# First full version of the DLRM tower: hand-synchronised two-chunk-deep pipeline of lookup, Gram products and MLP over five engines

A Trainium2 kernel in raw Bass, reviewed for correctness before it was run.

## The reference

~~~python
import numpy as np
import jax
import jax.numpy as jnp
def _softmax(x, axis=-1):
    return jax.nn.softmax(x, axis=axis)
def _gelu(x):
    return jax.nn.gelu(x, approximate=True)
def _silu(x):
    return jax.nn.silu(x)
def _sigmoid(x):
    return jax.nn.sigmoid(x)
def _layernorm(x, axis=-1, eps=1e-05):
    m = jnp.mean(x, axis=axis, keepdims=True)
    v = jnp.var(x, axis=axis, keepdims=True)
    return (x - m) / jnp.sqrt(v + eps)
def _scatter_add(tgt, idx, src, axis=0):
    return tgt.at[idx].add(src)
def _segment_sum(src, seg, n):
    return jax.ops.segment_sum(src, seg, n)
kernel_name = 'mk_dlrm_tower_d1_rec_r8_4ed4d6'
def setup_inputs(seed: int=0):
    np.random.seed(seed)
    _w = jnp.asarray
    def _rec_inputs():
        import jax
        import jax.numpy as jnp
        _tk = jax.random.key(seed)
        ids = jnp.stack([jax.random.randint(jax.random.fold_in(_tk, 200 + f), (2048,), 0, v, jnp.int32) for f, v in enumerate([12500, 1000, 1250, 1000, 1000, 1000, 1000, 12500, 12500, 125000, 1000, 1250, 1000, 12500, 1000, 1250, 1000, 1000, 12500, 12500, 1000, 12500, 12500, 1000, 1250, 1000])], axis=1)
        tbl_0 = 0.05 * jax.random.normal(jax.random.fold_in(_tk, 500 + 0), (12500, 128), jnp.float32)
        tbl_1 = 0.05 * jax.random.normal(jax.random.fold_in(_tk, 500 + 1), (1000, 128), jnp.float32)
        tbl_2 = 0.05 * jax.random.normal(jax.random.fold_in(_tk, 500 + 2), (1250, 128), jnp.float32)
        tbl_3 = 0.05 * jax.random.normal(jax.random.fold_in(_tk, 500 + 3), (1000, 128), jnp.float32)
        tbl_4 = 0.05 * jax.random.normal(jax.random.fold_in(_tk, 500 + 4), (1000, 128), jnp.float32)
        tbl_5 = 0.05 * jax.random.normal(jax.random.fold_in(_tk, 500 + 5), (1000, 128), jnp.float32)
        tbl_6 = 0.05 * jax.random.normal(jax.random.fold_in(_tk, 500 + 6), (1000, 128), jnp.float32)
        tbl_7 = 0.05 * jax.random.normal(jax.random.fold_in(_tk, 500 + 7), (12500, 128), jnp.float32)
        tbl_8 = 0.05 * jax.random.normal(jax.random.fold_in(_tk, 500 + 8), (12500, 128), jnp.float32)
        tbl_9 = 0.05 * jax.random.normal(jax.random.fold_in(_tk, 500 + 9), (125000, 128), jnp.float32)
        tbl_10 = 0.05 * jax.random.normal(jax.random.fold_in(_tk, 500 + 10), (1000, 128), jnp.float32)
        tbl_11 = 0.05 * jax.random.normal(jax.random.fold_in(_tk, 500 + 11), (1250, 128), jnp.float32)
        tbl_12 = 0.05 * jax.random.normal(jax.random.fold_in(_tk, 500 + 12), (1000, 128), jnp.float32)
        tbl_13 = 0.05 * jax.random.normal(jax.random.fold_in(_tk, 500 + 13), (12500, 128), jnp.float32)
        tbl_14 = 0.05 * jax.random.normal(jax.random.fold_in(_tk, 500 + 14), (1000, 128), jnp.float32)
        tbl_15 = 0.05 * jax.random.normal(jax.random.fold_in(_tk, 500 + 15), (1250, 128), jnp.float32)
        tbl_16 = 0.05 * jax.random.normal(jax.random.fold_in(_tk, 500 + 16), (1000, 128), jnp.float32)
        tbl_17 = 0.05 * jax.random.normal(jax.random.fold_in(_tk, 500 + 17), (1000, 128), jnp.float32)
        tbl_18 = 0.05 * jax.random.normal(jax.random.fold_in(_tk, 500 + 18), (12500, 128), jnp.float32)
        tbl_19 = 0.05 * jax.random.normal(jax.random.fold_in(_tk, 500 + 19), (12500, 128), jnp.float32)
        tbl_20 = 0.05 * jax.random.normal(jax.random.fold_in(_tk, 500 + 20), (1000, 128), jnp.float32)
        tbl_21 = 0.05 * jax.random.normal(jax.random.fold_in(_tk, 500 + 21), (12500, 128), jnp.float32)
        tbl_22 = 0.05 * jax.random.normal(jax.random.fold_in(_tk, 500 + 22), (12500, 128), jnp.float32)
        tbl_23 = 0.05 * jax.random.normal(jax.random.fold_in(_tk, 500 + 23), (1000, 128), jnp.float32)
        tbl_24 = 0.05 * jax.random.normal(jax.random.fold_in(_tk, 500 + 24), (1250, 128), jnp.float32)
        tbl_25 = 0.05 * jax.random.normal(jax.random.fold_in(_tk, 500 + 25), (1000, 128), jnp.float32)
        _rk = jax.random.fold_in(_tk, 7)
        r_dense_features = -0.000520686 + 1.00062 * jax.random.normal(jax.random.fold_in(_rk, 101), (2048, 128), jnp.float32)
        W_top1 = 0.0405887 * jax.random.normal(jax.random.fold_in(_tk, 801), (607, 512), jnp.float32)
        W_top2 = 0.0441942 * jax.random.normal(jax.random.fold_in(_tk, 802), (512, 256), jnp.float32)
        W_top3 = 0.0625 * jax.random.normal(jax.random.fold_in(_tk, 803), (256, 1), jnp.float32)
        b_top1 = jnp.zeros((512,), jnp.float32)
        b_top2 = jnp.zeros((256,), jnp.float32)
        return (r_dense_features, ids, tbl_0, tbl_1, tbl_2, tbl_3, tbl_4, tbl_5, tbl_6, tbl_7, tbl_8, tbl_9, tbl_10, tbl_11, tbl_12, tbl_13, tbl_14, tbl_15, tbl_16, tbl_17, tbl_18, tbl_19, tbl_20, tbl_21, tbl_22, tbl_23, tbl_24, tbl_25, W_top1, b_top1, W_top2, b_top2, W_top3)
    r_dense_features, ids, tbl_0, tbl_1, tbl_2, tbl_3, tbl_4, tbl_5, tbl_6, tbl_7, tbl_8, tbl_9, tbl_10, tbl_11, tbl_12, tbl_13, tbl_14, tbl_15, tbl_16, tbl_17, tbl_18, tbl_19, tbl_20, tbl_21, tbl_22, tbl_23, tbl_24, tbl_25, W_top1, b_top1, W_top2, b_top2, W_top3 = _rec_inputs()
    def _L0_rec_setup():
        import jax, jax.numpy as jnp
        import numpy as np
        B, F, D = (2048, 26, 128)
        key = jax.random.key(seed)
        k1, k2 = jax.random.split(key)
        dense_features = jax.random.normal(k1, (B, D), dtype=jnp.float32)
        sparse_values = jax.random.normal(k2, (B, F, D), dtype=jnp.float32)
        return {'dense_features': dense_features, 'sparse_values': sparse_values}
    _L0_rec_all = _L0_rec_setup()
    _L0_rec_in = {k: v for k, v in _L0_rec_all.items() if k in ()}
    del _L0_rec_all
    return {'r_dense_features': r_dense_features, 'ids': ids, 'tbl_0': tbl_0, 'tbl_1': tbl_1, 'tbl_2': tbl_2, 'tbl_3': tbl_3, 'tbl_4': tbl_4, 'tbl_5': tbl_5, 'tbl_6': tbl_6, 'tbl_7': tbl_7, 'tbl_8': tbl_8, 'tbl_9': tbl_9, 'tbl_10': tbl_10, 'tbl_11': tbl_11, 'tbl_12': tbl_12, 'tbl_13': tbl_13, 'tbl_14': tbl_14, 'tbl_15': tbl_15, 'tbl_16': tbl_16, 'tbl_17': tbl_17, 'tbl_18': tbl_18, 'tbl_19': tbl_19, 'tbl_20': tbl_20, 'tbl_21': tbl_21, 'tbl_22': tbl_22, 'tbl_23': tbl_23, 'tbl_24': tbl_24, 'tbl_25': tbl_25, 'W_top1': W_top1, 'b_top1': b_top1, 'W_top2': W_top2, 'b_top2': b_top2, 'W_top3': W_top3}
def reference(r_dense_features, ids, tbl_0, tbl_1, tbl_2, tbl_3, tbl_4, tbl_5, tbl_6, tbl_7, tbl_8, tbl_9, tbl_10, tbl_11, tbl_12, tbl_13, tbl_14, tbl_15, tbl_16, tbl_17, tbl_18, tbl_19, tbl_20, tbl_21, tbl_22, tbl_23, tbl_24, tbl_25, W_top1, b_top1, W_top2, b_top2, W_top3):
    import jax
    import jax.numpy as jnp
    def _L0_rec_ref(dense_features, sparse_values):
        import jax, jax.numpy as jnp
        import numpy as np
        B, F, D = (2048, 26, 128)
        sd = jnp.einsum('bfd,bd->bf', sparse_values, dense_features)
        ss = jnp.einsum('bfd,bgd->bfg', sparse_values, sparse_values)
        iu, ju = jnp.triu_indices(F, k=1)
        pairs = ss[:, iu, ju]
        return jnp.concatenate([dense_features, sd, pairs], axis=1)
    e = jnp.stack([tbl_0[ids[:, 0]], tbl_1[ids[:, 1]], tbl_2[ids[:, 2]], tbl_3[ids[:, 3]], tbl_4[ids[:, 4]], tbl_5[ids[:, 5]], tbl_6[ids[:, 6]], tbl_7[ids[:, 7]], tbl_8[ids[:, 8]], tbl_9[ids[:, 9]], tbl_10[ids[:, 10]], tbl_11[ids[:, 11]], tbl_12[ids[:, 12]], tbl_13[ids[:, 13]], tbl_14[ids[:, 14]], tbl_15[ids[:, 15]], tbl_16[ids[:, 16]], tbl_17[ids[:, 17]], tbl_18[ids[:, 18]], tbl_19[ids[:, 19]], tbl_20[ids[:, 20]], tbl_21[ids[:, 21]], tbl_22[ids[:, 22]], tbl_23[ids[:, 23]], tbl_24[ids[:, 24]], tbl_25[ids[:, 25]]], axis=1)
    z = _L0_rec_ref(r_dense_features, e)
    z = z.reshape(z.shape[0], -1)
    h = jnp.concatenate([z, r_dense_features], axis=1)
    h = jnp.maximum(h @ W_top1 + b_top1, 0.0)
    h = jnp.maximum(h @ W_top2 + b_top2, 0.0)
    y = h @ W_top3
    return y
_drawn_inputs = setup_inputs
def setup_inputs(seed=0):
    import zlib
    import numpy as np
    out = dict(_drawn_inputs(seed))
    spreads = {'b_top1': (0.0, 0.1), 'b_top2': (0.0, 0.1)}
    factors = {}
    for name, (base, spread) in spreads.items():
        noise = np.random.default_rng([zlib.crc32(name.encode()), seed]).standard_normal(out[name].shape)
        drawn = base * np.exp(spread * noise) if base else spread * noise
        out[name] = jnp.asarray(drawn.astype(out[name].dtype))
    for name, factor in factors.items():
        out[name] = (out[name] * factor).astype(out[name].dtype)
    return out
~~~

## The kernel

A first version; none has passed the check yet.

The kernel computes the whole tower in one pass over eight chunks of 256 samples. Six small tables stay in SBUF as float32r high and low parts and are looked up by one-hot matmuls; the other twenty features are gathered by indirect DMA and transposed on the PE. While chunk p is looked up, the Gram products of chunk p-1 and the pair extraction and MLP of chunk p-2 run in the same sixteen steps. Each PSUM bank pair and SBUF ring is guarded by counting semaphores, and the two dense blocks of `W_top1` are folded into one.

~~~python
from contextlib import ExitStack
import concourse.bass as bass
from concourse import mybir
B, F, D = 2048, 26, 128
H1, H2 = 512, 256
NPAIR = F * (F - 1) // 2
ONE_HOT = (1, 3, 4, 5, 6, 10)
ROWS = 1000
GATHERED = tuple(f for f in range(F) if f not in ONE_HOT)
NO, NG = len(ONE_HOT), len(GATHERED)
CH = 256
NCH = B // CH
TILES = CH // 128
GROUPS = CH // 4
FW = F + 1
KT = 8
KP = ROWS // KT
SPLIT = KP // 16 * 16
OH_SLOTS = NO // 2
TR_SLOTS = NG // 2
SLOTS = OH_SLOTS + TR_SLOTS
OH_AT = tuple(1 + 4 * i for i in range(OH_SLOTS))
TR_AT = tuple(j for j in range(SLOTS) if j not in OH_AT)
STEPS = 16
OH_RING = 2
G_BANKS = 4
G_GROUPS = GROUPS // G_BANKS
A_BANKS = -(-F // 4)
Z_TILES = ((0, 128), (128, 128), (256, F + NPAIR - 256))
A_USES = A_BANKS + len(Z_TILES)
Z_STEP = A_BANKS + 1
L1_STEP = Z_STEP + len(Z_TILES)
L2_STEP = L1_STEP + 3
M_USES = 4
def pair_offset(i):
    return F + i * (F - 1) - i * (i - 1) // 2
def wait(eng, sem, value):
    if not isinstance(value, int) or value > 0:
        eng.wait_ge(sem, value)
def dlrm_tower(nc, dense_t, ids_gather, ids_one_hot, tables, w1, b1, w2, b2, w3, out):
    f32, f32r, i32 = mybir.dt.float32, mybir.dt.float32r, mybir.dt.int32
    ALU, ACT = mybir.AluOpType, mybir.ActivationFunctionType
    ctx = ExitStack()
    with ctx:
        def sb(name, shape, dt=f32):
            return ctx.enter_context(nc.sbuf_tensor(name, shape, dt))
        def banks(name, n):
            return [ctx.enter_context(nc.psum_tensor(f"{name}{i}", [128, 512], f32)) for i in range(n)]
        def sem(name):
            return ctx.enter_context(nc.semaphore(name))
        ident = sb("ident", [128, 128])
        first_row = sb("first_row", [128, 1])
        table = sb("table", [128, KT, D])
        table_hi = sb("table_hi", [128, NO, KT, D], f32r)
        table_lo = sb("table_lo", [128, NO, KT, D], f32r)
        idx = [sb(f"idx{i}", [128, TILES * NG], i32) for i in range(2)]
        rows = sb("rows", [128, TR_SLOTS, 2, TILES, D])
        idb = [sb(f"idb{i}", [128, NO, CH], i32) for i in range(2)]
        one_hot = [sb(f"one_hot{i}", [128, KT, CH], f32r) for i in range(OH_RING)]
        xt = sb("xt", [128, B])
        et = [sb(f"et{i}", [128, CH * FW + 32 - FW]) for i in range(2)]
        gram = [sb(f"gram{i}", [128, GROUPS * F]) for i in range(2)]
        z = sb("z", [128, 4, F + NPAIR])
        zt = sb("zt", [128, len(Z_TILES), CH])
        h1 = sb("h1", [128, H1 // 128, CH])
        h2 = sb("h2", [128, H2 // 128, CH])
        y = [sb(f"y{i}", [1, CH]) for i in range(2)]
        w1x = sb("w1x", [128, H1])
        w1x2 = sb("w1x2", [128, H1])
        w1z = sb("w1z", [128, len(Z_TILES), H1])
        w2s = sb("w2s", [128, H1 // 128, H2])
        w3s = sb("w3s", [128, H2 // 128])
        b1s = sb("b1s", [128, H1 // 128])
        b2s = sb("b2s", [128, H2 // 128])
        et_ps = banks("et_ps", 2)
        g_ps = banks("g_ps", 2)
        a_ps = banks("a_ps", 2)
        m_ps = banks("m_ps", 2)
        idx_in = [sem(f"idx_in{i}") for i in range(2)]
        idb_in = [sem(f"idb_in{i}") for i in range(2)]
        table_in = sem("table_in")
        xt_in = sem("xt_in")
        w_in = sem("w_in")
        consts = sem("consts")
        table_split = sem("table_split")
        table_read = sem("table_read")
        w_ready = sem("w_ready")
        rows_in = [sem(f"rows_in{j}") for j in range(TR_SLOTS)]
        rows_used = sem("rows_used")
        oh_ready = sem("oh_ready")
        oh_used = sem("oh_used")
        et_done = sem("et_done")
        et_copied = sem("et_copied")
        xt_copied = sem("xt_copied")
        g_done = sem("g_done")
        g_copied = sem("g_copied")
        a_done = sem("a_done")
        a_copied = sem("a_copied")
        m_done = sem("m_done")
        m_copied = sem("m_copied")
        y_out = [sem(f"y_out{i}") for i in range(2)]
        block = ctx.enter_context(nc.Block())
        def phases(eng, phase):
            for p in range(2):
                phase(p, p)
            with eng.Fori(1, NCH // 2) as pair:
                phase(2 * pair, 0)
                phase(2 * pair + 1, 1)
            for p in range(NCH, NCH + 2):
                phase(p, p % 2)
        def lookup(p):
            return not isinstance(p, int) or p < NCH
        def grams(p):
            return not isinstance(p, int) or 1 <= p <= NCH
        def mlp(p):
            return not isinstance(p, int) or p >= 2
        @block.sync
        def _(sp):
            def load_ids(p, par):
                wait(sp, rows_used, (p - 1) * TR_SLOTS)
                sp.dma_start(idx[par][:, :], ids_gather[bass.ds(p, 1), :, :].rearrange("a p n -> (a p) n"))\
                    .then_inc(idx_in[par], 16)
                wait(sp, oh_ready, (p - 1) * NO)
                sp.dma_start(idb[par][:, :, :],
                             ids_one_hot[bass.ds(p, 1), :, :].broadcast_to([128, NO, CH]))\
                    .then_inc(idb_in[par], 16)
            def store(p, par):
                wait(sp, m_copied, (p + 1) * M_USES)
                sp.dma_start(out[bass.ds(p, 1), :], y[par][:, :]).then_inc(y_out[par], 16)
            load_ids(0, 0)
            load_ids(1, 1)
            for n, f in enumerate(ONE_HOT):
                wait(sp, table_read, 2 * n)
                src = tables[f].rearrange("(p k) d -> p k d", k=KT)
                sp.dma_start(table[0:SPLIT, :, :], src[0:SPLIT]).then_inc(table_in, 16)
                sp.dma_start(table[SPLIT:KP, :, :], src[SPLIT:KP]).then_inc(table_in, 16)
            with sp.Fori(1, NCH // 2) as pair:
                load_ids(2 * pair, 0)
                load_ids(2 * pair + 1, 1)
                store(2 * pair - 2, 0)
                store(2 * pair - 1, 1)
            for p in range(NCH - 2, NCH):
                store(p, p % 2)
            for par in range(2):
                sp.wait_ge(y_out[par], 16 * NCH // 2)
        @block.gpsimd
        def _(pool):
            nc.gpsimd.memset(ident[:, :], 0.0).then_inc(consts, 1)
            nc.gpsimd.iota(first_row[:, :], [[0, 1]], base=0, channel_multiplier=KT,
                           allow_small_or_imprecise_dtypes=True).then_inc(consts, 1)
            for t in et:
                nc.gpsimd.memset(t[:, CH * FW:], 0.0).then_inc(consts, 1)
            pool.wait_ge(consts, 4)
            nc.gpsimd.affine_select(out=ident[:, :], in_=ident[:, :], compare_op=ALU.not_equal, fill=1.0,
                                    base=0, pattern=[[-1, 128]], channel_multiplier=1).then_inc(consts, 1)
            def gathers(p, par):
                wait(pool, idx_in[par], (p - par) * 8 + 16)
                for j in range(TR_SLOTS):
                    wait(pool, rows_used, (p - 1) * TR_SLOTS + j + 1)
                    for n in range(2):
                        for t in range(TILES):
                            k = 2 * j + n
                            i = t * NG + k
                            nc.gpsimd.indirect_dma_start(
                                out=rows[:, j, n, t, :], out_offset=None, in_=tables[GATHERED[k]],
                                in_offset=bass.IndirectOffsetOnAxis(idx[par][:, i:i + 1], 0))\
                                .then_inc(rows_in[j], 16)
            gathers(0, 0)
            gathers(1, 1)
            with pool.Fori(1, NCH // 2) as pair:
                gathers(2 * pair, 0)
                gathers(2 * pair + 1, 1)
        @block.scalar
        def _(act):
            act.dma_start(xt[:, :], dense_t).then_inc(xt_in, 16)
            act.dma_start(w1x[:, :], w1[0:D, :]).then_inc(w_in, 16)
            act.dma_start(w1x2[:, :], w1[D + F + NPAIR:, :]).then_inc(w_in, 16)
            for k, (at, n) in enumerate(Z_TILES):
                act.dma_start(w1z[0:n, k, :], w1[D + at:D + at + n, :]).then_inc(w_in, 16)
            act.dma_start(w2s[:, :, :], w2.rearrange("(k p) n -> p k n", p=128)).then_inc(w_in, 16)
            act.dma_start(w3s[:, :], w3).then_inc(w_in, 16)
            act.dma_start(b1s[:, :], b1).then_inc(w_in, 16)
            act.dma_start(b2s[:, :], b2).then_inc(w_in, 16)
            act.wait_ge(xt_in, 16)
            act.wait_ge(w_in, 16 * 9)
            def phase(p, par):
                if lookup(p):
                    wait(act, g_done, (p - 1) * G_BANKS)
                    e3 = et[par][:, 0:CH * FW].rearrange("d (b f) -> d b f", f=FW)
                    nc.scalar.copy(e3[:, :, F], xt[:, bass.ds(p * CH, CH)]).then_inc(xt_copied, 1)
                for s in range(STEPS):
                    if grams(p) and s % 4 == 3:
                        bank = s // 4
                        wait(act, g_done, (p - 1) * G_BANKS + bank + 1)
                        if bank == 0:
                            wait(act, a_done, (p - 2) * A_USES)
                        n = G_GROUPS * F
                        nc.scalar.copy(gram[1 - par][:, bank * n:(bank + 1) * n], g_ps[bank % 2][:, 0:n])\
                            .then_inc(g_copied, 1)
                    if mlp(p):
                        m0 = (p - 2) * M_USES
                        if s in (L1_STEP, L1_STEP + 1):
                            u = s - L1_STEP
                            wait(act, m_done, m0 + u + 1)
                            for n in range(2):
                                m = 2 * u + n
                                last = nc.scalar.activation(h1[:, m, :], m_ps[u][:, n * CH:(n + 1) * CH], ACT.Relu,
                                                            bias=b1s[:, m:m + 1])
                            last.then_inc(m_copied, 1)
                        if s == L2_STEP:
                            wait(act, m_done, m0 + 3)
                            for m in range(2):
                                last = nc.scalar.activation(h2[:, m, :], m_ps[0][:, m * CH:(m + 1) * CH], ACT.Relu,
                                                            bias=b2s[:, m:m + 1])
                            last.then_inc(m_copied, 1)
                    if lookup(p) and s < SLOTS:
                        wait(act, et_done, p * SLOTS + s + 1)
                        fs = [GATHERED[2 * TR_AT.index(s) + n] if s in TR_AT else ONE_HOT[2 * OH_AT.index(s) + n]
                              for n in range(2)]
                        dst = e3[:, :, fs[0]:fs[1] + 1:fs[1] - fs[0]].rearrange("d b f -> d f b")
                        src = et_ps[(par * SLOTS + s) % 2][:, :].rearrange("d (f b) -> d f b", f=2)
                        nc.scalar.copy(dst, src).then_inc(et_copied, 1)
                if mlp(p):
                    wait(act, m_done, (p - 2) * M_USES + 4)
                    wait(act, y_out[par], (p - 2 - par) * 8)
                    nc.scalar.copy(y[par][:, :], m_ps[1][0:1, 0:CH]).then_inc(m_copied, 1)
            phases(act, phase)
        @block.vector
        def _(dve):
            dve.wait_ge(w_in, 16 * 9)
            nc.vector.tensor_tensor(w1x[:, :], w1x[:, :], w1x2[:, :], ALU.add).then_inc(w_ready, 1)
            for n in range(NO):
                dve.wait_ge(table_in, 32 * (n + 1))
                nc.vector.tensor_copy(table_hi[0:KP, n], table[0:KP]).then_inc(table_read, 1)
                dve.wait_ge(table_read, 2 * n + 1)
                nc.vector.tensor_tensor(table_lo[0:KP, n], table[0:KP], table_hi[0:KP, n].bitcast(f32),
                                        ALU.subtract).then_inc(table_read, 1)
            dve.wait_ge(consts, 5)
            def build(p, par, n):
                wait(dve, oh_used, p * NO + n + 1 - OH_RING)
                for k in range(KT):
                    last = nc.vector.tensor_scalar(one_hot[(par * NO + n) % OH_RING][0:KP, k, :], idb[par][0:KP, n, :],
                                                   first_row[0:KP, 0:1], float(k), ALU.subtract, ALU.is_equal)
                last.then_inc(oh_ready, 1)
            def phase(p, par):
                if lookup(p):
                    wait(dve, idb_in[par], (p - par) * 8 + 16)
                for s in range(STEPS):
                    if mlp(p):
                        a0 = (p - 2) * A_USES
                        if s < A_BANKS:
                            wait(dve, a_done, a0 + s + 1)
                            if s == 0:
                                wait(dve, a_done, a0)
                            cols = min(4, F - 4 * s)
                            ps = a_ps[s % 2][0:GROUPS, 0:cols * 128].rearrange("g (i q f) -> g i q f", i=cols, q=4)
                            for i in range(4 * s, 4 * s + cols):
                                if i < F - 1:
                                    at = pair_offset(i)
                                    nc.vector.tensor_copy(z[0:GROUPS, :, at:at + F - 1 - i], ps[:, i % 4, :, i + 1:F])
                            nc.vector.tensor_copy(z[0:GROUPS, :, 4 * s:4 * s + cols].rearrange("g q i -> g i q"),
                                                  ps[:, :, :, F]).then_inc(a_copied, 1)
                        if Z_STEP <= s < L1_STEP:
                            u = s - Z_STEP
                            n = Z_TILES[u][1]
                            wait(dve, a_done, a0 + A_BANKS + u + 1)
                            if u == 0:
                                wait(dve, m_done, (p - 2) * M_USES)
                            nc.vector.tensor_copy(zt[0:n, u, :].rearrange("z (g q) -> z q g", q=4),
                                                  a_ps[(A_BANKS + u) % 2][0:n, 0:CH].rearrange("z (q g) -> z q g", q=4))\
                                .then_inc(a_copied, 1)
                    if lookup(p) and s in OH_AT:
                        i = OH_AT.index(s)
                        build(p, par, 2 * i)
                        build(p, par, 2 * i + 1)
            phases(dve, phase)
        @block.tensor
        def _(pe):
            pe.wait_ge(consts, 5)
            pe.wait_ge(w_ready, 1)
            def phase(p, par):
                for s in range(STEPS):
                    if grams(p):
                        bank = s // 4
                        if s == 0:
                            wait(pe, et_copied, p * SLOTS)
                            wait(pe, xt_copied, p)
                        if s % 4 == 0:
                            wait(pe, g_copied, (p - 1) * G_BANKS + bank - 1)
                        e = et[1 - par]
                        for grp in range(s * GROUPS // STEPS, (s + 1) * GROUPS // STEPS):
                            for q in range(4):
                                b, c = (4 * grp + q) * FW, grp % G_GROUPS * F
                                last = nc.tensor.matmul(g_ps[bank % 2][32 * q:32 * q + 32, c:c + F], e[:, b:b + 32],
                                                        e[:, b:b + F], start=True, stop=True)
                        if s % 4 == 3:
                            last.then_inc(g_done, 1)
                    if mlp(p):
                        a0 = (p - 2) * A_USES
                        if s < A_BANKS:
                            if s == 0:
                                wait(pe, g_copied, (p - 1) * G_BANKS)
                            wait(pe, a_copied, a0 + max(s - 1, 0))
                            for i in range(4 * s, min(4 * s + 4, F)):
                                last = nc.tensor.transpose(a_ps[s % 2][0:GROUPS, i % 4 * 128:i % 4 * 128 + 128],
                                                           gram[par][:, i:GROUPS * F:F], ident[:, :])
                            last.then_inc(a_done, 1)
                        if Z_STEP <= s < L1_STEP:
                            u = s - Z_STEP
                            at, n = Z_TILES[u]
                            wait(pe, a_copied, a0 + (A_BANKS if u == 0 else A_BANKS + u - 1))
                            for q in range(4):
                                last = nc.tensor.transpose(a_ps[(A_BANKS + u) % 2][0:n, q * GROUPS:(q + 1) * GROUPS],
                                                           z[0:GROUPS, q, at:at + n], ident[0:GROUPS, 0:GROUPS])
                            last.then_inc(a_done, 1)
                        m0 = (p - 2) * M_USES
                        if s in (L1_STEP, L1_STEP + 1):
                            u = s - L1_STEP
                            wait(pe, m_copied, m0)
                            wait(pe, a_copied, a0 + A_BANKS + len(Z_TILES))
                            for n in range(2):
                                m = 2 * u + n
                                dst = m_ps[u][:, n * CH:(n + 1) * CH]
                                nc.tensor.matmul(dst, w1x[:, m * 128:(m + 1) * 128], xt[:, bass.ds((p - 2) * CH, CH)],
                                                 start=True, stop=False)
                                for k, (_, rows_k) in enumerate(Z_TILES):
                                    last = nc.tensor.matmul(dst, w1z[0:rows_k, k, m * 128:(m + 1) * 128],
                                                            zt[0:rows_k, k, :], start=False, stop=k == len(Z_TILES) - 1)
                            last.then_inc(m_done, 1)
                        if s == L2_STEP:
                            wait(pe, m_copied, m0 + 2)
                            for m in range(2):
                                for k in range(4):
                                    last = nc.tensor.matmul(m_ps[0][:, m * CH:(m + 1) * CH],
                                                            w2s[:, k, m * 128:(m + 1) * 128], h1[:, k, :],
                                                            start=k == 0, stop=k == 3)
                            last.then_inc(m_done, 1)
                    if lookup(p) and s < SLOTS:
                        ps = et_ps[(par * SLOTS + s) % 2]
                        wait(pe, et_copied, p * SLOTS + s - 1)
                        if s in TR_AT:
                            j = TR_AT.index(s)
                            wait(pe, rows_in[j], (p + 1) * 16 * 2 * TILES)
                            for n in range(2):
                                for t in range(TILES):
                                    last = nc.tensor.transpose(ps[:, n * CH + t * 128:n * CH + (t + 1) * 128],
                                                               rows[:, j, n, t, :], ident[:, :])
                            last.then_inc(rows_used, 1)
                        else:
                            for n in range(2):
                                i = 2 * OH_AT.index(s) + n
                                oh = one_hot[(par * NO + i) % OH_RING]
                                wait(pe, oh_ready, p * NO + i + 1)
                                for k in range(KT):
                                    for part in (table_hi, table_lo):
                                        last = nc.tensor.matmul(ps[:, n * CH:(n + 1) * CH], part[0:KP, i, k, :],
                                                                oh[0:KP, k, :], start=k == 0 and part is table_hi,
                                                                stop=k == KT - 1 and part is table_lo)
                                last.then_inc(oh_used, 1)
                if mlp(p):
                    wait(pe, m_copied, (p - 2) * M_USES + 3)
                    for k in range(2):
                        last = nc.tensor.matmul(m_ps[1][0:1, 0:CH], w3s[:, k:k + 1], h2[:, k, :],
                                                start=k == 0, stop=k == 1)
                    last.then_inc(m_done, 1)
            phases(pe, phase)
def kernel(**inputs):
    import numpy as np
    import concourse.bacc as bacc
    from concourse.bass_utils import run_bass_kernel_spmd
    nc = bacc.Bacc("TRN2", target_bir_lowering=False, num_devices=1)
    arrays = {}
    def give(name, a):
        a = np.ascontiguousarray(a)
        arrays[name] = a
        return nc.dram_tensor(name, a.shape, mybir.dt.from_np(a.dtype), kind="ExternalInput").ap()
    ids = np.asarray(inputs["ids"])
    gather = ids[:, list(GATHERED)].reshape(NCH, TILES, 128, NG).transpose(0, 2, 1, 3).reshape(NCH, 128, TILES * NG)
    one_hot = ids[:, list(ONE_HOT)].reshape(NCH, CH, NO).transpose(0, 2, 1)
    args = [
        give("dense_t", np.asarray(inputs["r_dense_features"]).T),
        give("ids_gather", gather),
        give("ids_one_hot", one_hot),
        [give(f"tbl_{f}_in", np.asarray(inputs[f"tbl_{f}"])) for f in range(F)],
        give("w1", np.asarray(inputs["W_top1"])),
        give("b1", np.asarray(inputs["b_top1"]).reshape(H1 // 128, 128).T),
        give("w2", np.asarray(inputs["W_top2"])),
        give("b2", np.asarray(inputs["b_top2"]).reshape(H2 // 128, 128).T),
        give("w3", np.asarray(inputs["W_top3"]).reshape(H2 // 128, 128).T),
    ]
    out = nc.dram_tensor("out", (NCH, CH), mybir.dt.float32, kind="ExternalOutput").ap()
    dlrm_tower(nc, *args, out)
    r = run_bass_kernel_spmd(nc, [arrays], core_ids=[0])
    return r.results[0]["out"].reshape(B, 1)
~~~

## The check

The check is the build for the chip, then a run in the instruction-level simulator with its race detector on. The run must end, and the outputs must be finite and agree with the reference within bounds. The ways it can end:

A. it passes
B. a data race: two accesses to the same memory (SBUF, PSUM or DRAM) that nothing orders, a PSUM bank conflict among them
C. a semaphore race: a wait that different increments can meet, or an increment or clear that is not ordered with a wait and can change what the wait sees
D. deadlock or hang: instructions wait on each other for ever, whether the build finds the cycle, the simulator stops, or the run times out
E. NaN or inf turns up in an output or on the way
F. wrong values: finite, but they differ from the reference by more than the check allows
G. a read of memory that was never written or still holds another tile's data, or an access out of bounds
H. the build refuses the kernel: no space, an operand or instruction that the hardware rules do not allow, or a check of the builder such as low-precision accumulation
I. the chip stops the program with an error

## The review, before the run

The order below follows risk: the semaphore ledger first, then buffers, space, layout and numerics.

**Lookup banks `et_ps`.** PE writes them and ACT copies them into `et`. The return direction is `wait(pe, et_copied, p * SLOTS + s - 1)`, fed by `nc.scalar.copy(dst, src).then_inc(et_copied, 1)`. The forward direction is `wait(act, et_done, p * SLOTS + s + 1)`.

A search for the producer of `et_done` finds only the declaration and this wait. In the PE lookup branch the transpose arm ends in `last.then_inc(rows_used, 1)` and the one-hot arm in `last.then_inc(oh_used, 1)`. Nothing after the `if`/`else` increments `et_done`, and no other engine does.

With numbers, in phase 0:
- ACT passes `xt_in` and `w_in`, copies the dense column, then waits at s=0 for `et_done >= 1`. The value stays 0.
- PE does slot 0 into bank 0 and slot 1 into bank 1. At s=2 it waits for `et_copied >= 1`, which only ACT can supply.
- DVE builds one-hots 0 to 3, then needs `oh_used >= 3` for the fifth and sees 2.
- Pool issues chunk 0, then the j=0 gathers of chunk 1, and stops at `rows_used >= 2`.
- SP stops in its loop at `rows_used >= 10`.

All five engines are then stuck. This place deserves the least trust.

**Can something be reported earlier?** Accesses before the stall were checked for a race.
- `table`: reload waits on `table_read >= 2*n`; DVE waits on `table_in >= 32*(n+1)`, the total of both pieces. Safe.
- `table_lo` reads `table_hi` after `table_read >= 2*n+1`. Safe.
- `ident` and the `et` tails: four increments, then `affine_select` as the fifth; PE and DVE wait for 5. Safe.
- `rows`: 4 DMAs per slot give 64, and PE waits for `(p + 1) * 16 * 2 * TILES`. Refill waits on `rows_used`. Safe.
- `one_hot`: the ring of 2 is guarded by `oh_used` at `p*NO + n - 1`. Safe.
- `w_in`: nine DMAs, waits for 144. Safe.

**Later counts, sound by themselves.**
- `g_done`/`g_copied`: 4 per phase, two banks, one-use lag.
- `a_done`/`a_copied`: 7+3=10 per phase. The first Z use takes bank 1 after `a0 + 7`.
- `m_done`/`m_copied`: 4 per phase. The final `m_ps[1]` write waits for three copies.
- `gram` reuse waits on `a_done >= (p-2)*10`.
- `et` reuse waits on `g_done >= (p-1)*4`.
- `y` reuse waits on `y_out` at `(p-2-par)*8`, which is 16 per earlier store.

**Space.** SBUF comes to about 211.4 KB per partition against about 213 KB usable (208 KiB; the Trainium skill's "SBUF — State Buffer"). It is tight but fits. PSUM uses 2+2+2+2=8 banks.

**Build rules.** Gram matmuls write partitions `32 * q:32 * q + 32`, including q=3 at partition 96. The skill's "TensorE: Matmul & The Clock Gate" lists 96 as a legal column start, though a builder that derives the position itself might be stricter. The float32r operands are written as float32r by DVE. Loop-valued waits and `bass.ds` slices on `xt` carry some API risk.

**Layout and bounds.** The last `e[:, b:b+32]` ends at 6885+32=6917, exactly the tensor width, and its tail is zeroed. `pair_offset` gives 26, 51, 75, matching `triu` order. `W_top1` rows split as 128+26+325+128=607. Row `8p+k` of a table matches `(id - 8p) == k`. All 128 `gram` partitions are written.

**Accumulation groups.** Each half-bank group finishes before the next `start=True` in that bank, so clearing the bits loses nothing.

**Numerics.** The high and low split keeps the lookup close to fp32, and the remaining matmuls are fp32. There is no exp or division, so NaN has no source short of an unwritten read, and none was found.

Chances: A 1%, B 2%, C 1%, D 86%, E 0.5%, F 1%, G 1%, H 7%, I 0.5%.

Forecast: D

## The result

The version deadlocked.

~~~text
DeadlockException: Deadlock detected!
simulate(): machine quiescent with 29 timeline(s) still parked — deadlock:
  core 0 I-1116: parked on SemWait { wait: SyncWait { sync_type: semaphore, id: 123, ant_name: Some("oh_used"), wait_mode: sem_ge_imm, wait_value: Some(3), wait_reg: None }, receive_overhead_ns: 7 }
  core 0 I-1117: parked on DeviceAcquire { device: Engine { engine: DVE, component: WAIT_STAGE }, role: OTHER, parts: DeviceParts { mask: 65535, mode: 0 } }
  core 0 I-1118: parked on DeviceAcquire { device: Engine { engine: DVE, component: WAIT_STAGE }, role: OTHER, parts: DeviceParts { mask: 65535, mode: 0 } }
  core 0 I-1119: parked on DeviceAcquire { device: Engine { engine: DVE, component: WAIT_STAGE }, role: OTHER, parts: DeviceParts { mask: 65535, mode: 0 } }
  core 0 I-1120: parked on DeviceAcquire { device: Engine { engine: DVE, component: WAIT_STAGE }, role: OTHER, parts: DeviceParts { mask: 65535, mode: 0 } }
  core 0 I-1121: parked on DeviceAcquire { device: Engine { engine: DVE, component: WAIT_STAGE }, role: OTHER, parts: DeviceParts { mask: 65535, mode: 0 } }
  core 0 I-1122: parked on DeviceAcquire { device: Engine { engine: DVE, component: WAIT_STAGE }, role: OTHER, parts: DeviceParts { mask: 65535, mode: 0 } }
  core 0 I-1123: parked on DeviceAcquire { device: Engine { engine: DVE, component: WAIT_STAGE }, role: OTHER, parts: DeviceParts { mask: 65535, mode: 0 } }
  core 0 I-1125: parked on DeviceAcquire { device: Engine { engine: DVE, component: WAIT_STAGE }, role: OTHER, parts: DeviceParts { mask: 65535, mode: 0 } }
  core 0 I-1129: parked on DeviceAcquire { device: Engine { engine: DVE, component: ISSUE_QUEUE }, role: OTHER, parts: DeviceParts { mask: 65535, mode: 0 } }
  core 0 I-1621: parked on SemWait { wait: SyncWait { sync_type: semaphore, id: 125, ant_name: Some("et_copied"), wait_mode: sem_ge_imm, wait_value: Some(1), wait_reg: None }, receive_overhead_ns: 12 }
  core 0 I-289: parked on SemWait { wait: SyncWait { sync_type: semaphore, id: 121, ant_name: Some("rows_used"), wait_mode: sem_ge_imm, wait_value: Some(2), wait_reg: None }, receive_overhead_ns: 8 }
  core 0 I-3807: parked on SemWait { wait: SyncWait { sync_type: semaphore, id: 121, ant_name: Some("rows_used"), wait_mode: sem_ge_reg, wait_value: None, wait_reg: Some("SP_tmp_82") }, receive_overhead_ns: 0 }
  core 0 I-741: parked on SemWait { wait: SyncWait { sync_type: semaphore, id: 124, ant_name: Some("et_done"), wait_mode: sem_ge_imm, wait_value: Some(1), wait_reg: None }, receive_overhead_
~~~

## The repair

A later version passed the same check. Against the failing version:

~~~diff
--- before.py
+++ after.py
@@ -22,7 +22,6 @@
 OH_AT = tuple(1 + 4 * i for i in range(OH_SLOTS))
 TR_AT = tuple(j for j in range(SLOTS) if j not in OH_AT)
 STEPS = 16
-OH_RING = 2
 G_BANKS = 4
 G_GROUPS = GROUPS // G_BANKS
 A_BANKS = -(-F // 4)
@@ -56,7 +55,7 @@
         idx = [sb(f"idx{i}", [128, TILES * NG], i32) for i in range(2)]
         rows = sb("rows", [128, TR_SLOTS, 2, TILES, D])
         idb = [sb(f"idb{i}", [128, NO, CH], i32) for i in range(2)]
-        one_hot = [sb(f"one_hot{i}", [128, KT, CH], f32r) for i in range(OH_RING)]
+        one_hot = [sb(f"one_hot{i}", [128, KT, CH], f32r) for i in range(2)]
         xt = sb("xt", [128, B])
         et = [sb(f"et{i}", [128, CH * FW + 32 - FW]) for i in range(2)]
         gram = [sb(f"gram{i}", [128, GROUPS * F]) for i in range(2)]
@@ -86,7 +85,6 @@
         table_read = sem("table_read")
         w_ready = sem("w_ready")
         rows_in = [sem(f"rows_in{j}") for j in range(TR_SLOTS)]
-        rows_used = sem("rows_used")
         oh_ready = sem("oh_ready")
         oh_used = sem("oh_used")
         et_done = sem("et_done")
@@ -95,11 +93,15 @@
         g_done = sem("g_done")
         g_copied = sem("g_copied")
         a_done = sem("a_done")
-        a_copied = sem("a_copied")
+        a_free = sem("a_free")
         m_done = sem("m_done")
-        m_copied = sem("m_copied")
+        m_free = sem("m_free")
         y_out = [sem(f"y_out{i}") for i in range(2)]
+        y_free = sem("y_free")
+        waits_apart = sem("waits_apart")
         block = ctx.enter_context(nc.Block())
+        def apart(eng):
+            eng.sem_inc(waits_apart, 1)
         def phases(eng, phase):
             for p in range(2):
                 phase(p, p)
@@ -117,7 +119,7 @@
         @block.sync
         def _(sp):
             def load_ids(p, par):
-                wait(sp, rows_used, (p - 1) * TR_SLOTS)
+                wait(sp, et_done, (p - 2) * SLOTS + TR_AT[-1] + 1)
                 sp.dma_start(idx[par][:, :], ids_gather[bass.ds(p, 1), :, :].rearrange("a p n -> (a p) n"))\
                     .then_inc(idx_in[par], 16)
                 wait(sp, oh_ready, (p - 1) * NO)
@@ -125,8 +127,10 @@
                              ids_one_hot[bass.ds(p, 1), :, :].broadcast_to([128, NO, CH]))\
                     .then_inc(idb_in[par], 16)
             def store(p, par):
-                wait(sp, m_copied, (p + 1) * M_USES)
+                wait(sp, m_free, (p + 1) * M_USES + 2)
                 sp.dma_start(out[bass.ds(p, 1), :], y[par][:, :]).then_inc(y_out[par], 16)
+                wait(sp, y_out[par], (p - par) * 8 + 16)
+                sp.sem_inc(y_free, 1)
             load_ids(0, 0)
             load_ids(1, 1)
             for n, f in enumerate(ONE_HOT):
@@ -141,8 +145,6 @@
                 store(2 * pair - 1, 1)
             for p in range(NCH - 2, NCH):
                 store(p, p % 2)
-            for par in range(2):
-                sp.wait_ge(y_out[par], 16 * NCH // 2)
         @block.gpsimd
         def _(pool):
             nc.gpsimd.memset(ident[:, :], 0.0).then_inc(consts, 1)
@@ -156,7 +158,8 @@
             def gathers(p, par):
                 wait(pool, idx_in[par], (p - par) * 8 + 16)
                 for j in range(TR_SLOTS):
-                    wait(pool, rows_used, (p - 1) * TR_SLOTS + j + 1)
+                    wait(pool, et_done, (p - 1) * SLOTS + TR_AT[j] + 1)
+                    apart(pool)
                     for n in range(2):
                         for t in range(TILES):
                             k = 2 * j + n
@@ -172,6 +175,8 @@
                 gathers(2 * pair + 1, 1)
         @block.scalar
         def _(act):
+            act.sem_inc(m_free, 2)
+            act.sem_inc(y_free, 2)
             act.dma_start(xt[:, :], dense_t).then_inc(xt_in, 16)
             act.dma_start(w1x[:, :], w1[0:D, :]).then_inc(w_in, 16)
             act.dma_start(w1x2[:, :], w1[D + F + NPAIR:, :]).then_inc(w_in, 16)
@@ -192,8 +197,6 @@
                     if grams(p) and s % 4 == 3:
                         bank = s // 4
                         wait(act, g_done, (p - 1) * G_BANKS + bank + 1)
-                        if bank == 0:
-                            wait(act, a_done, (p - 2) * A_USES)
                         n = G_GROUPS * F
                         nc.scalar.copy(gram[1 - par][:, bank * n:(bank + 1) * n], g_ps[bank % 2][:, 0:n])\
                             .then_inc(g_copied, 1)
@@ -206,13 +209,13 @@
                                 m = 2 * u + n
                                 last = nc.scalar.activation(h1[:, m, :], m_ps[u][:, n * CH:(n + 1) * CH], ACT.Relu,
                                                             bias=b1s[:, m:m + 1])
-                            last.then_inc(m_copied, 1)
+                            last.then_inc(m_free, 1)
                         if s == L2_STEP:
                             wait(act, m_done, m0 + 3)
                             for m in range(2):
                                 last = nc.scalar.activation(h2[:, m, :], m_ps[0][:, m * CH:(m + 1) * CH], ACT.Relu,
                                                             bias=b2s[:, m:m + 1])
-                            last.then_inc(m_copied, 1)
+                            last.then_inc(m_free, 1)
                     if lookup(p) and s < SLOTS:
                         wait(act, et_done, p * SLOTS + s + 1)
                         fs = [GATHERED[2 * TR_AT.index(s) + n] if s in TR_AT else ONE_HOT[2 * OH_AT.index(s) + n]
@@ -222,11 +225,12 @@
                         nc.scalar.copy(dst, src).then_inc(et_copied, 1)
                 if mlp(p):
                     wait(act, m_done, (p - 2) * M_USES + 4)
-                    wait(act, y_out[par], (p - 2 - par) * 8)
-                    nc.scalar.copy(y[par][:, :], m_ps[1][0:1, 0:CH]).then_inc(m_copied, 1)
+                    wait(act, y_free, p - 2 + 1)
+                    nc.scalar.copy(y[par][:, :], m_ps[1][0:1, 0:CH]).then_inc(m_free, 1)
             phases(act, phase)
         @block.vector
         def _(dve):
+            dve.sem_inc(a_free, 2)
             dve.wait_ge(w_in, 16 * 9)
             nc.vector.tensor_tensor(w1x[:, :], w1x[:, :], w1x2[:, :], ALU.add).then_inc(w_ready, 1)
             for n in range(NO):
@@ -237,9 +241,13 @@
                                         ALU.subtract).then_inc(table_read, 1)
             dve.wait_ge(consts, 5)
             def build(p, par, n):
-                wait(dve, oh_used, p * NO + n + 1 - OH_RING)
+                i = n // 2
+                if n % 2 == 0:
+                    wait(dve, oh_used, p * OH_SLOTS + i)
+                else:
+                    wait(dve, et_done, (p * SLOTS + OH_AT[i - 1] if i else (p - 1) * SLOTS + OH_AT[-1]) + 1)
                 for k in range(KT):
-                    last = nc.vector.tensor_scalar(one_hot[(par * NO + n) % OH_RING][0:KP, k, :], idb[par][0:KP, n, :],
+                    last = nc.vector.tensor_scalar(one_hot[n % 2][0:KP, k, :], idb[par][0:KP, n, :],
                                                    first_row[0:KP, 0:1], float(k), ALU.subtract, ALU.is_equal)
                 last.then_inc(oh_ready, 1)
             def phase(p, par):
@@ -250,8 +258,6 @@
                         a0 = (p - 2) * A_USES
                         if s < A_BANKS:
                             wait(dve, a_done, a0 + s + 1)
-                            if s == 0:
-                                wait(dve, a_done, a0)
                             cols = min(4, F - 4 * s)
                             ps = a_ps[s % 2][0:GROUPS, 0:cols * 128].rearrange("g (i q f) -> g i q f", i=cols, q=4)
                             for i in range(4 * s, 4 * s + cols):
@@ -259,16 +265,14 @@
                                     at = pair_offset(i)
                                     nc.vector.tensor_copy(z[0:GROUPS, :, at:at + F - 1 - i], ps[:, i % 4, :, i + 1:F])
                             nc.vector.tensor_copy(z[0:GROUPS, :, 4 * s:4 * s + cols].rearrange("g q i -> g i q"),
-                                                  ps[:, :, :, F]).then_inc(a_copied, 1)
+                                                  ps[:, :, :, F]).then_inc(a_free, 1)
                         if Z_STEP <= s < L1_STEP:
                             u = s - Z_STEP
                             n = Z_TILES[u][1]
                             wait(dve, a_done, a0 + A_BANKS + u + 1)
-                            if u == 0:
-                                wait(dve, m_done, (p - 2) * M_USES)
                             nc.vector.tensor_copy(zt[0:n, u, :].rearrange("z (g q) -> z q g", q=4),
                                                   a_ps[(A_BANKS + u) % 2][0:n, 0:CH].rearrange("z (q g) -> z q g", q=4))\
-                                .then_inc(a_copied, 1)
+                                .then_inc(a_free, 1)
                     if lookup(p) and s in OH_AT:
                         i = OH_AT.index(s)
                         build(p, par, 2 * i)
@@ -300,7 +304,8 @@
                         if s < A_BANKS:
                             if s == 0:
                                 wait(pe, g_copied, (p - 1) * G_BANKS)
-                            wait(pe, a_copied, a0 + max(s - 1, 0))
+                            wait(pe, a_free, a0 + s + 1)
+                            apart(pe)
                             for i in range(4 * s, min(4 * s + 4, F)):
                                 last = nc.tensor.transpose(a_ps[s % 2][0:GROUPS, i % 4 * 128:i % 4 * 128 + 128],
                                                            gram[par][:, i:GROUPS * F:F], ident[:, :])
@@ -308,7 +313,8 @@
                         if Z_STEP <= s < L1_STEP:
                             u = s - Z_STEP
                             at, n = Z_TILES[u]
-                            wait(pe, a_copied, a0 + (A_BANKS if u == 0 else A_BANKS + u - 1))
+                            wait(pe, a_free, a0 + A_BANKS + max(u + 1, 2))
+                            apart(pe)
                             for q in range(4):
                                 last = nc.tensor.transpose(a_ps[(A_BANKS + u) % 2][0:n, q * GROUPS:(q + 1) * GROUPS],
                                                            z[0:GROUPS, q, at:at + n], ident[0:GROUPS, 0:GROUPS])
@@ -316,8 +322,8 @@
                         m0 = (p - 2) * M_USES
                         if s in (L1_STEP, L1_STEP + 1):
                             u = s - L1_STEP
-                            wait(pe, m_copied, m0)
-                            wait(pe, a_copied, a0 + A_BANKS + len(Z_TILES))
+                            wait(pe, m_free, m0 + u + 1)
+                            wait(pe, a_free, a0 + A_BANKS + len(Z_TILES) + 2)
                             for n in range(2):
                                 m = 2 * u + n
                                 dst = m_ps[u][:, n * CH:(n + 1) * CH]
@@ -328,7 +334,7 @@
                                                             zt[0:rows_k, k, :], start=False, stop=k == len(Z_TILES) - 1)
                             last.then_inc(m_done, 1)
                         if s == L2_STEP:
-                            wait(pe, m_copied, m0 + 2)
+                            wait(pe, m_free, m0 + 2 + 2)
                             for m in range(2):
                                 for k in range(4):
                                     last = nc.tensor.matmul(m_ps[0][:, m * CH:(m + 1) * CH],
@@ -345,20 +351,20 @@
                                 for t in range(TILES):
                                     last = nc.tensor.transpose(ps[:, n * CH + t * 128:n * CH + (t + 1) * 128],
                                                                rows[:, j, n, t, :], ident[:, :])
-                            last.then_inc(rows_used, 1)
+                            last.then_inc(et_done, 1)
                         else:
                             for n in range(2):
                                 i = 2 * OH_AT.index(s) + n
-                                oh = one_hot[(par * NO + i) % OH_RING]
+                                oh = one_hot[n]
                                 wait(pe, oh_ready, p * NO + i + 1)
                                 for k in range(KT):
                                     for part in (table_hi, table_lo):
                                         last = nc.tensor.matmul(ps[:, n * CH:(n + 1) * CH], part[0:KP, i, k, :],
                                                                 oh[0:KP, k, :], start=k == 0 and part is table_hi,
                                                                 stop=k == KT - 1 and part is table_lo)
-                                last.then_inc(oh_used, 1)
+                                last.then_inc((oh_used, et_done)[n], 1)
                 if mlp(p):
-                    wait(pe, m_copied, (p - 2) * M_USES + 3)
+                    wait(pe, m_free, (p - 2) * M_USES + 3 + 2)
                     for k in range(2):
                         last = nc.tensor.matmul(m_ps[1][0:1, 0:CH], w3s[:, k:k + 1], h2[:, k, :],
                                                 start=k == 0, stop=k == 1)
~~~

## Why

**The fault.** `et_done = sem("et_done")` has one waiter in the code, `wait(act, et_done, p * SLOTS + s + 1)`, and no instruction increments it. The PE lookup branch fills `et_ps`. Its transpose arm ends in `last.then_inc(rows_used, 1)` and its one-hot arm in `last.then_inc(oh_used, 1)`. Each signals that an input has been read. Neither tells ACT that the PSUM bank is full.

**The stall in phase 0.** `OH_AT` is (1, 5, 9), so slot 0 is a transpose slot and slot 1 a one-hot slot.

- ACT, step 0: it waits for `et_done >= 1`. This wait stands before the copy that carries `.then_inc(et_copied, 1)`, so the copy is never reached.
- PE, steps 0 and 1: `wait(pe, et_copied, p * SLOTS + s - 1)` asks for -1 and then 0, so PE fills both banks. `rows_used` becomes 1 and `oh_used` becomes 2.
- PE, step 2: the same line asks for `et_copied >= 1`, ahead of the slot's transposes. Only ACT's first copy could supply it.
- DVE: `p * NO + n + 1 - OH_RING` is `n - 1` in phase 0. Builds 0 to 3 need at most 2. Build 4 needs 3.
- Pool: chunk 0 needs no wait on `rows_used`. In chunk 1, `(p - 1) * TR_SLOTS + j + 1` is 1 for j=0, which passes, and 2 for j=1, which does not.
- SP: the loop's first `load_ids` has p=2 and needs `rows_used >= 10`.

The message shows these five waits: `et_done` 1, `et_copied` 1, `oh_used` 3, `rows_used` 2, and `rows_used` against the register `SP_tmp_82`. The register's value is not printed; 10 comes from the code. The printed `DeviceAcquire` entries are further DVE instructions parked for that engine's wait stage or issue queue.

The root is a wait with no producer. PE waits for ACT, ACT waits for an increment that exists nowhere, and DVE, Pool and SP wait for PE.

**What removes it.** Two lines in the PE lookup branch do so:
- the transpose arm now ends in `last.then_inc(et_done, 1)`;
- the one-hot arm ends in `last.then_inc((oh_used, et_done)[n], 1)`, so the second half signals the full bank.

That gives 10 + 3 = 13 increments per phase, which is `SLOTS` and what ACT's wait counts. This cures the missing signal, because the increment sits on the instruction that finishes the bank.

**Lines the cure makes necessary.** `rows_used` loses its only increment, so its waiters move to `et_done`:
- Pool waits for `(p - 1) * SLOTS + TR_AT[j] + 1`. For p=1, j=1 that is 3: slots 0, 1 and 2 are done.
- SP waits for `(p - 2) * SLOTS + TR_AT[-1] + 1`, which is 13 for p=2, a whole phase.

`oh_used` now counts only the first one-hot of each slot. In `build`, even n therefore waits on `oh_used` and odd n on `et_done`. The ring index `n % 2` and the dropped `OH_RING` follow from that split.

**Lines unrelated to this deadlock.** These are the `a_copied` to `a_free` and `m_copied` to `m_free` renames with their starting value of 2 (net of it, PE's thresholds at s=0 and at `L1_STEP` are also lower by one), `y_free`, `waits_apart` with `apart`, the deleted extra waits on `a_done` and `m_done`, and the moved `y_out` waits. ACT, PE and DVE stopped in phase 0. `waits_apart` has increments but no waiter. The waits replaced in `grams` and `mlp` belong to later phases, and the `store` waits come behind SP's parked wait.

**Not settled.** No run shows the failing version with only the `et_done` changes, so whether the unrelated lines were also needed to pass is unknown. Whether one matmul could carry both its old increment and a new one is not shown either; the repair avoids the question.

## On a chip

The fault would also hang the chip: by the code, no instruction raises `et_done`, so ACT would wait for ever and every other engine behind it until the run timed out. The Trainium skill's "Debugging Trainium Hangs" lists an unsatisfiable set of semaphore waits as a cause of kernel hangs; this version was not run on a chip.

## The review in hindsight

The review was right in both letter and cause. The deciding step was to look up the producer of every awaited semaphore: "A search for the producer of `et_done` finds only the declaration and this wait." It then read the ends of both PE arms to rule out a hidden increment.

Its stall table agrees with the message on every printed value: `et_done` 1, `et_copied` 1, `oh_used` 3 and `rows_used` 2. Its figure of 10 for SP fits the register wait, though the message does not print that number.

Part stays unconfirmed, since the run did not get that far: the review's later counts for `a_copied`, `m_copied` and `y_out`. The section "Later counts, sound by themselves" covers `a_copied`, `m_copied` and `y_out`, which this run did not get far enough to test. The passing version reworked those semaphores, and nothing shown says whether that was needed.

## What to carry to other kernels

In a hand-synchronised kernel, list for each semaphore every increment and every wait before counting any values; a semaphore with waits and no increment stops the waiting engine at its first positive wait, and the program cannot end. A stage that both consumes an input and fills a bank owes a signal to whoever refills the input and to whoever drains the bank (one semaphore may serve both, as `et_done` does in the repaired transpose arm), so check the end of each branch for both. When a deadlock report lists several parked engines, follow each wait to its producer until one has none or the chain closes on itself: here the waits on `oh_used`, `rows_used` and `et_copied` were all consequences of `et_done`.
